# A change to a kernel

A Trainium2 kernel in Tile for eight cores. Each change is traced through the code before it is run; then its result is given, and at the end why.

## The inputs

From the reference program:

~~~python
kernel_name = 'mk_prb_d1_jaxref_r4_728603'
~~~

The reference program's inputs, by name, type and shape, before any split over the cores:

~~~text
L0_attn_x: bfloat16 [16, 1024, 256]
L0_attn_log_A: bfloat16 [256, 32]
L0_attn_B_w: bfloat16 [32, 256]
L0_attn_B_b: bfloat16 [32]
L0_attn_C_w: bfloat16 [32, 256]
L0_attn_C_b: bfloat16 [32]
L0_attn_D_skip: bfloat16 [256]
L0_attn_dt_w: bfloat16 [256, 256]
L0_attn_dt_b: bfloat16 [256]
L0_ffn_wg: bfloat16 [256, 8]
L0_ffn_w1: bfloat16 [8, 256, 1024]
L0_ffn_b1: bfloat16 [8, 1024]
L0_ffn_w2: bfloat16 [8, 1024, 256]
L0_ffn_b2: bfloat16 [8, 256]
~~~

## The kernel

This version passes the check below. Parts that the changes do not touch are left out, as marked.

~~~python
import numpy as np
import concourse.bass as bass
import concourse.tile as tile
from concourse import mybir
from concourse.kernels.custom_comms.mesh import tile_mesh_allgather_device
BF = mybir.dt.bfloat16
F32 = mybir.dt.float32
I32 = mybir.dt.int32
U32 = mybir.dt.uint32
ACTF = mybir.ActivationFunctionType
OP = mybir.AluOpType
AX = mybir.AxisListType
NCORE = 8
S = 1024
D = 256
NST = 32
E = 8
H = 1024
NT = 16
CAP = 4096
NSLOT_T = 39
NG = 4
GN = NST // NG
def input_shard_spec():
    return {"L0_attn_x": (("core_a", "core_b", "hbm"), None, None)}
def kernel(tc: tile.TileContext, ins: dict, outs: list) -> None:
    nc = tc.nc
# ... lines 28 to 34 stand in the diff
    iota8_d = nc.inline_tensor(np.arange(8, dtype=np.float32)[None, :], name="c_iota8")
    iotaj_d = nc.inline_tensor(
        np.repeat(np.arange(40, dtype=np.float32), 8)[None, :], name="c_iotaj"
    )
    before_d = nc.inline_tensor(np.tril(np.ones((8, 8), np.float32), -1), name="c_before")
    from contextlib import ExitStack
    with ExitStack() as stk:
        cst = stk.enter_context(tc.tile_pool(name="cst", bufs=1))
        big = stk.enter_context(tc.tile_pool(name="big", bufs=1))
        tmp = stk.enter_context(tc.tile_pool(name="tmp", bufs=2))
        rep = stk.enter_context(tc.tile_pool(name="rep", bufs=GN + 2))
        lop = stk.enter_context(tc.tile_pool(name="lop", bufs=3))
        ysp = stk.enter_context(tc.tile_pool(name="ysp", bufs=2 * NG + 1))
        ffp = stk.enter_context(tc.tile_pool(name="ffp", bufs=2))
        dr = stk.enter_context(tc.tile_pool(name="dr", bufs=1, space=bass.MemoryType.DRAM))
        psU = stk.enter_context(tc.psum_pool(name="psU", bufs=2))
        psY = stk.enter_context(tc.psum_pool(name="psY", bufs=1))
        psM = stk.enter_context(tc.psum_pool(name="psM", bufs=2))
# ... lines 53 to 67 stand in the diff
        nc.gpsimd.affine_select(
# ... lines 69 to 115 stand in the diff
        bcT = cst.tile([128, 2, 64], BF, name="bcT")
        pt = mtile([128, 2, D], BF)
        for k in range(2):
            for m in range(2):
                nc.tensor.transpose(pt[:, k, m * 128 : (m + 1) * 128], dtw[:, m, k * 128 : (k + 1) * 128], ident[:])
        nc.scalar.copy(wT[:], pt[:])
        pt = mtile([128, 2, 64], BF)
# ... lines 123 to 136 stand in the diff
            for i in range(lo, hi):
                st = tmp.tile([128, nc.vector.BN_STATS_DIM], F32, name="bnst", bufs=8)
                nc.vector.bn_stats(st[:], x_sb[:, i, :])
                sts.append(st)
            for i in range(lo, hi):
                nc.vector.bn_aggr(mv[:, i, :], sts[i - lo][:])
            lv = tmp.tile([128, 8], F32, name="lv")
            nc.scalar.activation(lv[:, 0 : hi - lo], mv[:, lo:hi, 1], ACTF.Ln, bias=eps[:])
            nc.scalar.activation(rstd[:, lo:hi], lv[:, 0 : hi - lo], ACTF.Exp, scale=-0.5)
        def normalise(lo, hi):
            for i in range(lo, hi):
                nc.vector.tensor_scalar(
                    xn[:, i, :], x_sb[:, i, :], mv[:, i, 0:1], rstd[:, i : i + 1], OP.subtract, OP.mult
                )
        def flip(dst, src, lo):
            p = mtile([128, 2, 512], BF)
            for k in range(2):
                for j in range(4):
                    nc.tensor.transpose(
                        p[:, k, j * 128 : (j + 1) * 128], src[:, lo + j, k * 128 : (k + 1) * 128], ident[:]
                    )
            nc.scalar.copy(dst[:, :, lo * 128 : (lo + 4) * 128], p[:])
        dt = big.tile([128, 2, NT * 128], F32, name="dt")
        wTok = big.tile([128, NT, D], BF, name="wTok")
        b_sb = big.tile([128, NT, NST], BF, name="b_sb")
        c_dram = [dr.tile([NST, S], BF, name="c_dram%d" % s) for s in range(2)]
        def proj_b(s, nb):
            pb = mtile([128, 4, NST])
            lo = s * 8 + nb * 4
            for j in range(4):
                for k in range(2):
                    nc.tensor.matmul(
                        pb[:, j, :],
                        lhsT=xnT[:, k, (lo + j) * 128 : (lo + j + 1) * 128],
                        rhs=bcT[:, k, 0:32],
                        start=k == 0,
                        stop=k == 1,
                    )
            nc.vector.tensor_tensor(
# ... lines 176 to 182 stand in the diff
                    nc.tensor.matmul(
                        pc[:],
                        lhsT=bcT[:, k, 32:64],
                        rhs=xnT[:, k, s * 1024 + nb * 512 : s * 1024 + (nb + 1) * 512],
# ... lines 187 to 196 stand in the diff
            for k in range(2):
                nc.tensor.matmul(
                    z[:], lhsT=wT[:, k, hf * 128 : (hf + 1) * 128], rhs=xnT[:, k, cols], start=k == 0, stop=k == 1
                )
            a = tmp.tile([128, 512], F32, name="sp_a")
            r = tmp.tile([128, 512], F32, name="sp_r")
            nc.scalar.activation(a[:], z[:], ACTF.Abs, bias=dtb_f[:, hf : hf + 1])
            if eng is nc.vector:
                nc.vector.tensor_scalar(r[:], z[:], dtb_f[:, hf : hf + 1], 0.0, OP.add, OP.max)
            else:
                nc.scalar.activation(r[:], z[:], ACTF.Relu, bias=dtb_f[:, hf : hf + 1])
            return a, r
        def dt_f(s, hf, nb, eng, a, r):
            cols = slice(s * 1024 + nb * 512, s * 1024 + (nb + 1) * 512)
            nc.scalar.activation(a[:], a[:], ACTF.Exp, scale=-1.0)
            nc.scalar.activation(a[:], a[:], ACTF.Ln, bias=1.0)
            eng.tensor_tensor(dt[:, hf, cols], r[:], a[:], OP.add)
            w = tmp.tile([128, 512], BF, name="w")
            eng.tensor_tensor(w[:], dt[:, hf, cols], xnT[:, hf, cols], OP.mult)
            return w
        def proj_w(s, hf, nb, w):
            p = mtile([128, 4, 128], BF)
            for j in range(4):
                nc.tensor.transpose(p[:, j, :], w[:, j * 128 : (j + 1) * 128], ident[:])
            lo = s * 8 + nb * 4
            nc.scalar.copy(wTok[:, lo : lo + 4, hf * 128 : (hf + 1) * 128], p[:])
        y_parts = {}
        reps = {}
        cost = {"P": 0.0, "D": 0.0}
        def rep_load(s, n):
            nc.sync.dma_start(
                out=reps[s, n][0][:],
                in_=c_dram[s][n : n + 1, :].partition_broadcast(128).rearrange("p o t -> p (o t)"),
            )
        def rep_tiles(s, n, load=True):
            cr = rep.tile([128, 1024], BF, name="cr")
            dg = rep.tile([128, 8, 128], BF, name="dg")
            nc.gpsimd.affine_select(
                out=dg[:],
                in_=b_sb[:, s * 8 : (s + 1) * 8, n : n + 1].to_broadcast([128, 8, 128]),
                pattern=[[0, 8], [1, 128]],
                compare_op=OP.is_equal,
                fill=0.0,
                base=0,
                channel_multiplier=-1,
            )
            cost["P"] += 1.05
            reps[s, n] = cr, dg
            if load:
# ... lines 246 to 253 left out
        for lo, hi in CUTS:
            units += [(1, NG - 1, hf, (NG - 1) * GN + q, lo, hi) for hf in range(2) for q in range(GN)]
            ends.append(len(units) - 1)
        NU = len(units)
        carry = cst.tile([128, 2 * GN], BF, name="carry")
        y_last = {}
        ab, uu, hh, hcs, ys_ps = {}, {}, {}, {}, {}
        def emit_a(i):
            s, g, hf, n, lo, hi = units[i]
            t = lop.tile([128, 1024], F32, name="ab", tag="abar", bufs=4)
            nc.scalar.activation(
                t[:, 0 : hi - lo], dt[:, hf, s * 1024 + lo : s * 1024 + hi], ACTF.Exp, scale=negA[:, hf, n : n + 1]
            )
            ab[i] = t
# ... lines 268 to 278 left out
                )
            uu[i] = u
        def emit_s(i):
            s, g, hf, n, lo, hi = units[i]
            w = hi - lo
            h = lop.tile([128, 1024], BF, name="h", tag="h", bufs=4)
            c = hf * GN + n % GN
            nc.vector.tensor_tensor_scan(
                h[:, 0:w], ab.pop(i)[:, 0:w], uu.pop(i)[:, 0:w],
                0.0 if lo == 0 else carry[:, c : c + 1], OP.mult, OP.add,
            )
            if hi < 1024:
                nc.vector.tensor_copy(carry[:, c : c + 1], h[:, w - 1 : w])
                cost["D"] += 0.06
            hh[i] = h
            cost["D"] += 0.06 + 2.133 * w / 1024
        def emit_h(i, eng):
            s, g, hf, n, lo, hi = units[i]
            w = hi - lo
            hc = lop.tile([128, 1024], BF, name="hc", tag="hc", bufs=4)
            eng.tensor_tensor(hc[:, 0:w], hh.pop(i)[:, 0:w], reps[s, n][0][:, lo:hi], OP.mult)
            hcs[i] = hc
        def emit_n(i):
            s, g, hf, n, lo, hi = units[i]
            q = n - g * GN
            w = hi - lo
            blocks = [(b, min(b + 512, w)) for b in range(0, w, 512)]
            if q == 0:
                ys_ps[0] = [psY.tile([128, 512], F32, name="y%d" % nb) for nb in range(len(blocks))]
            hc = hcs.pop(i)
            for nb, (b0, b1) in enumerate(blocks):
                nc.tensor.matmul(
                    ys_ps[0][nb][:, 0 : b1 - b0], lhsT=ident[:], rhs=hc[:, b0:b1],
                    start=q == 0, stop=q == GN - 1,
                )
            if q == GN - 1:
                ys = ysp.tile([128, 1024], BF, name="ys")
                for nb, (b0, b1) in enumerate(blocks):
                    nc.scalar.copy(ys[:, b0:b1], ys_ps[0][nb][:, 0 : b1 - b0])
                if w == 1024:
                    y_parts[s, hf, g] = ys
                else:
                    for j in range(lo // 128, hi // 128):
                        y_last[hf, j] = ys[:, j * 128 - lo : (j + 1) * 128 - lo]
        gate = cst.tile([128, NT, 2], F32, name="gate")
        slot = cst.tile([128, NT, 2], I32, name="slot")
        te = cst.tile([1, 40], I32, name="te")
        xd = dr.tile([40 * 128, D], BF, name="xd")
        od = dr.tile([40 * 128, D], BF, name="od")
# ... lines 328 to 338 stand in the diff
                in_=zero[:].unsqueeze(1).to_broadcast([128, 10, 1024]),
            )
            R["xT"] = big.tile([128, 2, NT * 128], BF, name="xT", tag="xT")
        def router_1():
            xT = R["xT"]
            pl = mtile([128, NT + 1, E])
            for j in range(NT):
                for k in range(2):
                    nc.tensor.matmul(
                        pl[:, j, :], lhsT=xT[:, k, j * 128 : (j + 1) * 128], rhs=wg[:, k, :], start=k == 0, stop=k == 1
# ... lines 349 to 354 stand in the diff
            t1 = r_tile("t1", sh)
            nc.vector.tensor_tensor(
                t1[:], mv[:, :, 0:1].to_broadcast(sh), cs[:].unsqueeze(1).to_broadcast(sh), OP.mult
            )
            nc.vector.tensor_tensor(lg[:], pl[:, 0:NT, :], t1[:], OP.subtract)
            nc.vector.tensor_tensor(lg[:], lg[:], rstd[:].unsqueeze(2).to_broadcast(sh), OP.mult)
            r_tile("mx", [128, NT, 8])
            r_tile("ix", [128, NT, 8], U32)
            cost["D"] += 0.9
        def router_2(lo):
            for j in range(lo, lo + 8):
                nc.vector.max(R["mx"][:, j, :], R["lg"][:, j, :])
            for j in range(lo, lo + 8):
                nc.vector.max_index(R["ix"][:, j, :], R["mx"][:, j, :], R["lg"][:, j, :])
            cost["D"] += 1.25
        def router_3():
            mx, ix = R["mx"], R["ix"]
            ed = r_tile("ed", [128, NT])
            nc.vector.tensor_tensor(ed[:], mx[:, :, 1], mx[:, :, 0], OP.subtract)
            nc.scalar.activation(ed[:], ed[:], ACTF.Exp)
            ixf = r_tile("ixf", [128, NT, 2])
            nc.vector.tensor_copy(ixf[:], ix[:, :, 0:2])
            mask = r_tile("mask", sh4, BF)
            for k in range(2):
                nc.vector.tensor_tensor(
# ... lines 380 to 388 stand in the diff
            nc.tensor.matmul(pp[:, 0, :, :].rearrange("p i c -> p (i c)"), lhsT=upper[:], rhs=mflat, start=True, stop=True)
            nc.tensor.matmul(pp[:, 1, :, :].rearrange("p i c -> p (i c)"), lhsT=ones[:], rhs=mflat, start=True, stop=True)
            tot = r_tile("tot", [128, NT, 2 * E])
            pre = r_tile("pre", sh4)
            nc.scalar.copy(tot[:], pp[:, 1, :, :])
# ... lines 394 to 400 stand in the diff
                nc.vector.tensor_copy(nx[:, 0:stp, :], cum[:, 0:stp, :])
                nc.vector.tensor_tensor(nx[:, stp:, :], cum[:, stp:, :], cum[:, : NT - stp, :], OP.add)
                cum = nx
            grand = r_tile("grand", [128, 2, E])
            nc.vector.tensor_copy(grand[:], cum[:, NT - 1, :].rearrange("p (k e) -> p k e", k=2))
            pref = pre[:].rearrange("p i k e -> p i (k e)")
            nc.vector.tensor_tensor(pref, pref, cum[:], OP.add)
            nc.vector.tensor_tensor(pref, pref, tot[:], OP.subtract)
            every = r_tile("every", [128, 8, 2 * E])
            tile_mesh_allgather_device(
                tc, every[:], grand[:].rearrange("p k e -> p (k e)"), "R p f -> S p R f", replica_groups=groups
            )
            cost["D"] += 2.3
        def router_5():
            grand, pre, mask = R["grand"], R["pre"], R["mask"]
            ne = r_tile("ne", [128, E])
            nc.vector.tensor_tensor(ne[:], grand[:, 0, :], grand[:, 1, :], OP.add)
            nc.vector.tensor_scalar(ne[:], ne[:], 127.0, None, OP.add)
            nti = r_tile("nti", [128, E], I32)
            nc.vector.tensor_copy(nti[:], ne[:])
            nc.vector.tensor_single_scalar(nti[:], nti[:], 7, OP.arith_shift_right)
            ntf = r_tile("ntf", [128, E])
            nc.vector.tensor_copy(ntf[:], nti[:])
            one8 = r_tile("one8", [128, E])
            nc.vector.memset(one8[:], 1.0)
            inc = r_tile("inc", [128, E])
            nc.vector.tensor_tensor_scan(inc[:], one8[:], ntf[:], 0.0, OP.mult, OP.add)
            off = r_tile("off", [128, 2, E])
            nc.vector.tensor_tensor(off[:, 0, :], inc[:], ntf[:], OP.subtract)
            nc.vector.tensor_scalar(off[:, 0, :], off[:, 0, :], 128.0, None, OP.mult)
            nc.vector.tensor_tensor(off[:, 1, :], off[:, 0, :], grand[:, 0, :], OP.add)
            t2 = tmp.tile(sh4, F32, name="t2", tag="cum0", bufs=1)
            nc.vector.tensor_tensor(t2[:], pre[:], off[:].unsqueeze(1).to_broadcast(sh4), OP.add)
            nc.vector.tensor_tensor(t2[:], t2[:], mask[:], OP.mult)
# ... lines 435 to 442 stand in the diff
            nc.vector.tensor_copy(te[:], tef[:])
            cost["D"] += 3.0
        scattered = []
        def scatter(j):
            for k in range(2):
                w = nc.gpsimd.indirect_dma_start(
                    out=xd[:, :],
                    out_offset=bass.IndirectOffsetOnAxis(ap=slot[:, j, k : k + 1].bitcast(U32), axis=0),
                    in_=xn[:, j, :],
                    in_offset=None,
                )
                tc.declare_no_dep(w.ins, group="scatter", reason="the slots of two scatters differ")
                tc.add_to_no_dep_group("scatter", w.ins)
                scattered.append(w)
# ... lines 457 to 463 stand in the diff
                gp[:].rearrange("p k e -> p (k e)"), tv[:].rearrange("p r c -> p c r"), axis=AX.X, op=OP.add
            )
            all0 = r_tile("all0", [128, E])
            nc.vector.tensor_reduce(all0[:], every[:, :, 0:E].rearrange("p r e -> p e r"), axis=AX.X, op=OP.add)
            nc.vector.tensor_tensor(gp[:, 1, :], gp[:, 1, :], all0[:], OP.add)
            nc.vector.tensor_tensor(pre[:], pre[:], gp[:].unsqueeze(1).to_broadcast(sh4), OP.add)
            nc.vector.tensor_tensor(pre[:], pre[:], mask[:], OP.mult)
            loc = r_tile("loc", [128, NT, 2])
            nc.vector.tensor_reduce(loc[:], pre[:], axis=AX.X, op=OP.add)
            nc.vector.tensor_scalar(loc[:], loc[:], float(CAP), None, OP.is_lt)
            nc.vector.tensor_tensor(gate[:, :, 0], den[:], loc[:, :, 0], OP.mult)
            nc.vector.tensor_tensor(ed[:], ed[:], den[:], OP.mult)
# ... lines 476 to 518 stand in the diff
                start=True, stop=False, skip_group_check=True,
            )
            for c in range(4):
                for k in range(2):
# ... lines 523 to 536 stand in the diff
                nc.tensor.matmul(p[:], lhsT=hT[:, c, :], rhs=w2s[:, c, :], start=False, stop=c == 7)
            o = ffp.tile([128, D], BF, name="o_sb")
            nc.scalar.copy(o[:], p[:])
            nc.sync.dma_start(out=od[j * 128 : (j + 1) * 128, :], in_=o[:])
        of = {}
# ... lines 542 to 566 stand in the diff
                nc.tensor.matmul(
                    p[:, hf * 128 : (hf + 1) * 128], lhsT=xnT[:, hf, i * 128 : (i + 1) * 128], rhs=diagD[:, hf, :],
                    start=False, stop=False, skip_group_check=True,
                )
            for hf in range(2):
                for g in gs:
                    nc.tensor.matmul(
                        p[:, hf * 128 : (hf + 1) * 128],
                        lhsT=y_parts[s, hf, g][:, j * 128 : (j + 1) * 128],
                        rhs=ident[:],
                        start=False, stop=hf == 1 and g == gs[-1], skip_group_check=True,
                    )
            nc.scalar.copy(of[s][:, j, :], p[:])
        def experts(i, more):
            s, j = divmod(i, 8)
            p = mtile([128, D])
            if more:
                nc.tensor.matmul(p[:], lhsT=ident[:], rhs=of[s][:, j, :], start=True, stop=False, skip_group_check=True)
            for k in range(2):
                go, dgt = gath.pop((i, k))
                nc.tensor.matmul(
                    p[:], lhsT=dgt[:], rhs=go[:], start=k == 0 and not more, stop=k == 1, skip_group_check=True
                )
            nc.scalar.copy(of[s][:, j, :], p[:])
        def total_last(j):
            p = mtile([128, D])
            nc.tensor.matmul(p[:], lhsT=ident[:], rhs=of[1][:, j, :], start=True, stop=False, skip_group_check=True)
            for hf in range(2):
                nc.tensor.matmul(
                    p[:, hf * 128 : (hf + 1) * 128],
                    lhsT=y_last[hf, j],
                    rhs=ident[:],
                    start=False, stop=hf == 1, skip_group_check=True,
                )
            nc.scalar.copy(of[1][:, j, :], p[:])
        def send(s, pr):
            every = ffp.tile([128, NCORE, 2 * D], BF, name="every", tag="w12")
            tile_mesh_allgather_device(
                tc, every[:], of[s][:, 2 * pr : 2 * pr + 2, :].rearrange("p j d -> p (j d)"),
                "R p f -> S p R f", replica_groups=groups,
            )
            o4 = out[:, :, :].rearrange("(r s) (j p) d -> s j p r d", s=2, p=128)
            for q in range(2):
                nc.sync.dma_start(out=o4[s, 2 * pr + q], in_=every[:, :, q * D : (q + 1) * D])
        ET = mybir.EngineType
        todo = {}
# ... lines 613 to 647 stand in the diff
                    ws[hf, nb] = dt_f(1, hf, nb, nc.gpsimd, *dt_z(1, hf, nb, nc.gpsimd))
                    cost["P"] += 2.5
                at(steps, dt1)
                at(steps + 4, lambda hf=hf, nb=nb: proj_w(1, hf, nb, ws.pop((hf, nb))))
                steps += 4
        at(steps + 2, proj_b, 1, 0)
# ... lines 654 to 676 stand in the diff
            for pr in range(lo // 256, hi // 256):
                at(e + 3, send, 1, pr)
        with tc.manual_schedule(engines={ET.PE, ET.Activation, ET.DVE, ET.Pool}):
            V = nc.vector
# ... lines 681 to 686 stand in the diff
            flip(xnT, xn, 4)
            proj_b(0, 0)
            proj_w(0, 0, 0, w00)
            z01 = dt_z(0, 0, 1, V)
            proj_b(0, 1)
            w01 = dt_f(0, 0, 1, V, *z01)
            for n in range(GN):
                rep_tiles(0, n, load=False)
            emit_a(0)
            proj_w(0, 0, 1, w01)
            emit_u(0)
            emit_a(1)
            proj_c(0)
            for n in range(GN):
                rep_load(0, n)
            emit_u(1)
            emit_a(2)
            cost["P"] = 4.0
            cost["D"] = 0.0
            late = []
            lag = []
            for i in range(NU):
                w = (units[i][5] - units[i][4]) / 1024
                emit_s(i)
                for fn in late:
                    fn()
                late = []
                if cost["P"] + 2.08 * w <= cost["D"] + 1.0:
                    emit_h(i, nc.gpsimd)
                    cost["P"] += 0.07 + 2.01 * w
# ... lines 717 to 724 stand in the diff
                    emit_u(i + 2)
                q = i % (2 * GN)
                nxt = i // (2 * GN) + 1
                if nxt < 2 * NG:
                    s2, g2 = divmod(nxt, NG)
                    if 5 <= q < 7:
# ... lines 731 to 737 stand in the diff
            emit_n(NU - 2)
            emit_n(NU - 1)
            for i in sorted(todo):
                for fn, args in todo[i]:
                    fn(*args)
~~~

## The check

Each version is built for the chip and then run in the instruction-level simulator with its race detector on. The run must end, and the outputs must be finite and agree with the reference within bounds. A version can fail by a data race, a semaphore race, a deadlock, NaN or inf, wrong values, a read of memory that it has not written, or a refusal by the build. The simulator fills memory that was never written with NaN and refuses most reads of bytes that still belong to an earlier tile. Tile gives a tile its slot at its first write; tiles of one tag take their slots in the order in which the code first writes them, while other ready work may be reordered; a deadlock over slots is found when the kernel is built.

## Change 1, to the kernel above

~~~diff
--- before.py
+++ after.py
@@ -28,7 +28,6 @@
     x = ins["L0_attn_x"]
     out = outs[0]
     groups = [list(range(NCORE))]
-    upper_d = nc.inline_tensor(np.triu(np.ones((128, 128), np.float32), 1), name="c_upper")
     sel_d = nc.inline_tensor(
         np.kron(np.eye(8, dtype=np.float32), np.ones((1, 128), np.float32)), name="c_sel"
     )
@@ -53,15 +52,47 @@
         def mtile(shape, dt=F32):
             return psM.tile(shape, dt, name="m", tag="m")
         nc.scalar.preload_act_table_set("natural_log_exp_and_others")
-        x_sb = big.tile([128, NT, D], BF, name="x_sb")
-        for s in range(2):
-            for q in range(2):
-                eng = nc.sync if q == 0 else nc.scalar
-                lo = s * 8 + q * 4
-                eng.dma_start(
-                    out=x_sb[:, lo : lo + 4, :],
-                    in_=x[s, q * 512 : (q + 1) * 512, :].rearrange("(i p) d -> p i d", p=128),
-                )
+        x_sb = big.tile([128, NT, D], BF, name="x_sb", tag="x_sb")
+        def load_x(eng, s, q):
+            lo = s * 8 + q * 4
+            eng.dma_start(
+                out=x_sb[:, lo : lo + 4, :],
+                in_=x[s, q * 512 : (q + 1) * 512, :].rearrange("(i p) d -> p i d", p=128),
+            )
+        load_x(nc.sync, 0, 0)
+        dtw = tmp.tile([128, 2, D], BF, name="dtw", bufs=1)
+        nc.scalar.dma_start(out=dtw[:], in_=ins["L0_attn_dt_w"][:, :].rearrange("(k p) d -> p k d", p=128))
+        load_x(nc.scalar, 0, 1)
+        bcw = tmp.tile([64, D], BF, name="bcw", bufs=1)
+        nc.scalar.dma_start(out=bcw[0:32, :], in_=ins["L0_attn_B_w"][:, :])
+        nc.scalar.dma_start(out=bcw[32:64, :], in_=ins["L0_attn_C_w"][:, :])
+        dtb = cst.tile([128, 2], BF, name="dtb")
+        nc.sync.dma_start(out=dtb[:], in_=ins["L0_attn_dt_b"][:].rearrange("(k p) -> p k", p=128))
+        logA = tmp.tile([128, 2, NST], BF, name="logA", bufs=1)
+        nc.sync.dma_start(out=logA[:], in_=ins["L0_attn_log_A"][:, :].rearrange("(k p) n -> p k n", p=128))
+        bb = cst.tile([128, NST], BF, name="bb")
+        nc.sync.dma_start(
+            out=bb[:],
+            in_=ins["L0_attn_B_b"][:].rearrange("(o n) -> o n", o=1).partition_broadcast(128).rearrange("p o n -> p (o n)"),
+        )
+        cb = cst.tile([32, 1], BF, name="cb")
+        nc.sync.dma_start(out=cb[:], in_=ins["L0_attn_C_b"][:].rearrange("(p o) -> p o", o=1))
+        load_x(nc.sync, 1, 0)
+        load_x(nc.sync, 1, 1)
+        wg = cst.tile([128, 2, E], BF, name="wg")
+        nc.sync.dma_start(out=wg[:], in_=ins["L0_ffn_wg"][:, :].rearrange("(k p) e -> p k e", p=128))
+        dsk = cst.tile([128, 2], BF, name="dsk")
+        nc.sync.dma_start(out=dsk[:], in_=ins["L0_attn_D_skip"][:].rearrange("(k p) -> p k", p=128))
+        iota8 = cst.tile([128, 8], F32, name="iota8")
+        nc.sync.dma_start(out=iota8[:], in_=iota8_d[0:1, :].partition_broadcast(128).rearrange("p o e -> p (o e)"))
+        iotaj = cst.tile([1, 40, 8], BF, name="iotaj")
+        nc.gpsimd.memset(iotaj[:], 0.0)
+        pid = nc.sync.partition_id()
+        before = cst.tile([128, 8], F32, name="before")
+        nc.sync.dma_start(
+            out=before[:],
+            in_=before_d[bass.ds(pid, 1), :].partition_broadcast(128).rearrange("p o e -> p (o e)"),
+        )
         ones = cst.tile([128, 128], BF, name="ones")
         nc.gpsimd.memset(ones[:], 1.0)
         ident = cst.tile([128, 128], BF, name="ident")
@@ -69,47 +100,25 @@
             out=ident[:], in_=ones[:], pattern=[[1, 128]], compare_op=OP.is_equal, fill=0.0, base=0, channel_multiplier=-1
         )
         upper = cst.tile([128, 128], BF, name="upper")
-        nc.gpsimd.dma_start(out=upper[:], in_=upper_d[:, :])
+        nc.gpsimd.affine_select(
+            out=upper[:], in_=ones[:], pattern=[[1, 128]], compare_op=OP.is_gt, fill=0.0, base=0, channel_multiplier=-1
+        )
         sel = cst.tile([128, 1024], BF, name="sel")
-        nc.vector.memset(sel[:], 0.0)
+        nc.gpsimd.memset(sel[:], 0.0)
         nc.gpsimd.dma_start(out=sel[0:8, :], in_=sel_d[:, :])
-        iota8 = cst.tile([128, 8], F32, name="iota8")
-        nc.sync.dma_start(out=iota8[:], in_=iota8_d[0:1, :].partition_broadcast(128).rearrange("p o e -> p (o e)"))
-        iotaj = cst.tile([1, 40, 8], F32, name="iotaj")
-        nc.sync.dma_start(out=iotaj[:], in_=iotaj_d[0:1, :].rearrange("o (j e) -> o j e", e=8))
-        pid = nc.sync.partition_id()
-        before = cst.tile([128, 8], F32, name="before")
-        nc.sync.dma_start(
-            out=before[:],
-            in_=before_d[bass.ds(pid, 1), :].partition_broadcast(128).rearrange("p o e -> p (o e)"),
-        )
-        dtw = tmp.tile([128, 2, D], BF, name="dtw", bufs=1)
-        nc.scalar.dma_start(out=dtw[:], in_=ins["L0_attn_dt_w"][:, :].rearrange("(k p) d -> p k d", p=128))
-        bcw = tmp.tile([64, D], BF, name="bcw", bufs=1)
-        nc.scalar.dma_start(out=bcw[0:32, :], in_=ins["L0_attn_B_w"][:, :])
-        nc.scalar.dma_start(out=bcw[32:64, :], in_=ins["L0_attn_C_w"][:, :])
-        wg = cst.tile([128, 2, E], BF, name="wg")
-        nc.sync.dma_start(out=wg[:], in_=ins["L0_ffn_wg"][:, :].rearrange("(k p) e -> p k e", p=128))
-        dtb = cst.tile([128, 2], BF, name="dtb")
-        nc.sync.dma_start(out=dtb[:], in_=ins["L0_attn_dt_b"][:].rearrange("(k p) -> p k", p=128))
-        dsk = cst.tile([128, 2], BF, name="dsk")
-        nc.sync.dma_start(out=dsk[:], in_=ins["L0_attn_D_skip"][:].rearrange("(k p) -> p k", p=128))
-        cb = cst.tile([32, 1], BF, name="cb")
-        nc.sync.dma_start(out=cb[:], in_=ins["L0_attn_C_b"][:].rearrange("(p o) -> p o", o=1))
-        bb = cst.tile([128, NST], BF, name="bb")
-        nc.sync.dma_start(
-            out=bb[:],
-            in_=ins["L0_attn_B_b"][:].rearrange("(o n) -> o n", o=1).partition_broadcast(128).rearrange("p o n -> p (o n)"),
-        )
-        logA = tmp.tile([128, 2, NST], BF, name="logA", bufs=1)
-        nc.sync.dma_start(out=logA[:], in_=ins["L0_attn_log_A"][:, :].rearrange("(k p) n -> p k n", p=128))
+        nc.gpsimd.dma_start(out=iotaj[:], in_=iotaj_d[0:1, :].rearrange("o (j e) -> o j e", e=8))
         negA = cst.tile([128, 2, NST], F32, name="negA")
-        nc.scalar.activation(negA[:], logA[:], ACTF.Exp)
-        nc.gpsimd.tensor_scalar(negA[:], negA[:], -1.0, None, OP.mult)
         dtb_f = cst.tile([128, 2], F32, name="dtb_f")
         nc.gpsimd.tensor_copy(dtb_f[:], dtb[:])
         cb_f = cst.tile([32, 1], F32, name="cb_f")
-        nc.gpsimd.tensor_copy(cb_f[:], cb[:])
+        dsk_f = cst.tile([128, 2], F32, name="dsk_f")
+        diagD = cst.tile([128, 2, 128], BF, name="diagD")
+        def late_consts():
+            nc.gpsimd.tensor_copy(cb_f[:], cb[:])
+            nc.gpsimd.tensor_scalar(negA[:], negA[:], -1.0, None, OP.mult)
+            nc.gpsimd.tensor_copy(dsk_f[:], dsk[:])
+            for k in range(2):
+                nc.gpsimd.tensor_scalar(diagD[:, k, :], ident[:], dsk_f[:, k : k + 1], None, OP.mult)
         eps = cst.tile([128, 1], F32, name="eps")
         nc.vector.memset(eps[:], 1e-5)
         wT = cst.tile([128, 2, D], BF, name="wT")
@@ -123,14 +132,9 @@
         for k in range(2):
             nc.tensor.transpose(pt[:, k, :], bcw[:, k * 128 : (k + 1) * 128], ident[0:64, 0:64])
         nc.scalar.copy(bcT[:], pt[:])
-        diagD = cst.tile([128, 2, 128], BF, name="diagD")
-        dsk_f = cst.tile([128, 2], F32, name="dsk_f")
-        nc.gpsimd.tensor_copy(dsk_f[:], dsk[:])
-        for k in range(2):
-            nc.gpsimd.tensor_scalar(diagD[:, k, :], ident[:], dsk_f[:, k : k + 1], None, OP.mult)
         mv = cst.tile([128, NT, 2], F32, name="mv")
         rstd = cst.tile([128, NT], F32, name="rstd")
-        xn = big.tile([128, NT, D], BF, name="xn")
+        xn = big.tile([128, NT, D], BF, name="xn", tag="xn")
         xnT = big.tile([128, 2, NT * 128], BF, name="xnT")
         def stats(lo, hi):
             sts = []
@@ -176,7 +180,6 @@
                 b_sb[:, lo : lo + 4, :], pb[:], bb[:].unsqueeze(1).to_broadcast([128, 4, NST]), OP.add
             )
         def proj_c(s):
-            c_sb = tmp.tile([32, 1024], BF, name="c_sb", bufs=1)
             for nb in range(2):
                 pc = mtile([32, 512])
                 for k in range(2):
@@ -187,10 +190,9 @@
                         start=k == 0,
                         stop=k == 1,
                     )
-                nc.scalar.activation(
-                    c_sb[:, nb * 512 : (nb + 1) * 512], pc[:], ACTF.Identity, bias=cb_f[:, 0:1]
-                )
-            nc.sync.dma_start(out=c_dram[s][:, :], in_=c_sb[:])
+                c_sb = tmp.tile([32, 512], BF, name="c_sb", tag="w")
+                nc.scalar.activation(c_sb[:], pc[:], ACTF.Identity, bias=cb_f[:, 0:1])
+                nc.sync.dma_start(out=c_dram[s][:, nb * 512 : (nb + 1) * 512], in_=c_sb[:])
         def dt_z(s, hf, nb, eng):
             cols = slice(s * 1024 + nb * 512, s * 1024 + (nb + 1) * 512)
             z = mtile([128, 512])
@@ -328,11 +330,11 @@
         R = {}
         sh = [128, NT, E]
         sh4 = [128, NT, 2, E]
-        def r_tile(name, shape, dt_=F32):
-            R[name] = tmp.tile(shape, dt_, name="r_" + name, bufs=1)
+        def r_tile(name, shape, dt_=F32, tag=None):
+            R[name] = tmp.tile(shape, dt_, name="r_" + name, tag=tag or "r_" + name, bufs=1)
             return R[name]
         def router_0():
-            zero = ffp.tile([128, 1024], BF, name="zero", tag="hT")
+            zero = ffp.tile([128, 1024], BF, name="zero", tag="hT", bufs=3)
             nc.gpsimd.memset(zero[:], 0.0)
             nc.sync.dma_start(
                 out=xd[:, :].rearrange("(a p b) d -> p a (b d)", p=128, b=4),
@@ -349,6 +351,9 @@
                     )
             for k in range(2):
                 nc.tensor.matmul(pl[:, NT, :], lhsT=ones[:], rhs=wg[:, k, :], start=k == 0, stop=k == 1)
+            R["pl"] = pl
+        def router_1b():
+            pl = R["pl"]
             cs = r_tile("cs", [128, E])
             nc.vector.tensor_copy(cs[:], pl[:, NT, :])
             lg = r_tile("lg", sh)
@@ -380,9 +385,6 @@
                     mask[:, :, k, :], iota8[:].unsqueeze(1).to_broadcast(sh),
                     ixf[:, :, k : k + 1].to_broadcast(sh), OP.is_equal,
                 )
-            den = r_tile("den", [128, NT])
-            nc.vector.tensor_scalar(den[:], ed[:], 1.0, None, OP.add)
-            nc.vector.reciprocal(den[:], den[:])
             pp = mtile([128, 2, NT, 2 * E])
             R["pp"] = pp
             mflat = mask[:].rearrange("p i k e -> p (i k e)")
@@ -394,7 +396,10 @@
             nc.scalar.copy(pre[:].rearrange("p i k e -> p i (k e)"), pp[:, 0, :, :])
             cost["D"] += 1.0
         def router_4():
-            tot, pre = R["tot"], R["pre"]
+            tot, pre, ed = R["tot"], R["pre"], R["ed"]
+            den = r_tile("den", [128, NT])
+            nc.vector.tensor_scalar(den[:], ed[:], 1.0, None, OP.add)
+            nc.vector.reciprocal(den[:], den[:])
             cum = tot
             for lv, stp in enumerate((1, 2, 4, 8)):
                 nx = tmp.tile([128, NT, 2 * E], F32, name="cum%d" % (lv % 2), tag="cum%d" % (lv % 2), bufs=1)
@@ -435,8 +440,10 @@
             slf = r_tile("slf", [128, NT, 2])
             nc.vector.tensor_reduce(slf[:], t2[:], axis=AX.X, op=OP.add)
             nc.vector.tensor_copy(slot[:], slf[:])
-            tge = r_tile("tge", [1, 40, 8])
-            nc.vector.tensor_tensor(tge[:], iotaj[:], inc[0:1, :].unsqueeze(1).to_broadcast([1, 40, 8]), OP.is_ge)
+            incb = r_tile("incb", [1, E], BF)
+            nc.vector.tensor_copy(incb[:], inc[0:1, :])
+            tge = r_tile("tge", [1, 40, 8], BF, tag="r_tot")
+            nc.vector.tensor_tensor(tge[:], iotaj[:], incb[0:1, :].unsqueeze(1).to_broadcast([1, 40, 8]), OP.is_ge)
             tef = r_tile("tef", [1, 40])
             nc.vector.tensor_reduce(tef[:], tge[:], axis=AX.X, op=OP.add)
             nc.vector.tensor_scalar(tef[:], tef[:], 7.0, None, OP.min)
@@ -457,7 +464,7 @@
             cost["P"] += 1.95
         def router_6():
             every, pre, mask, ed, den = (R[k] for k in ("every", "pre", "mask", "ed", "den"))
-            tv = r_tile("tv", [128, 8, 2 * E])
+            tv = r_tile("tv", [128, 8, 2 * E], tag="r_t1")
             nc.vector.tensor_tensor(tv[:], every[:], before[:].unsqueeze(2).to_broadcast([128, 8, 2 * E]), OP.mult)
             gp = r_tile("gp", [128, 2, E])
             nc.vector.tensor_reduce(
@@ -476,43 +483,56 @@
             nc.vector.tensor_tensor(gate[:, :, 1], ed[:], loc[:, :, 1], OP.mult)
             cost["D"] += 1.8
         w1, b1, w2, b2 = (ins["L0_ffn_" + k] for k in ("w1", "b1", "w2", "b2"))
-        bias_t = [cst.tile([128, 128 + D], BF, name="bias%d" % k) for k in range(2)]
+        bias_t = [cst.tile([128, 128 + D], BF, name="bias%d" % k) for k in range(4)]
         for t in bias_t:
-            nc.vector.memset(t[:], 0.0)
+            nc.gpsimd.memset(t[:], 0.0)
         row0 = cst.tile([128, 128], BF, name="row0")
-        nc.vector.memset(row0[:], 0.0)
-        nc.vector.memset(row0[0:1, :], 1.0)
+        nc.gpsimd.memset(row0[:], 0.0)
+        nc.gpsimd.memset(row0[0:1, :], 1.0)
         F = {}
         def ffn_load(j):
             ev = nc.sync.value_load(te[0:1, j : j + 1], min_val=0, max_val=7)
-            w12 = ffp.tile([128, 4096], BF, name="w12", tag="w12")
+            if j % 4 < 2:
+                w12 = ffp.tile([128, 4096], BF, name="w12", tag="w12")
+            else:
+                w12 = big.tile([128, 4096], BF, name="w12", tag="xn" if j % 4 == 2 else "x_sb")
             w1s = w12[:, 0:2048].rearrange("p (k h) -> p k h", k=2)
             w2s = w12[:, 2048:4096].rearrange("p (k d) -> p k d", k=8)
             nc.sync.dma_start(out=w1s, in_=w1[bass.ds(ev, 1), :, :].rearrange("o (k p) h -> p (o k) h", p=128))
             nc.sync.dma_start(out=w2s, in_=w2[bass.ds(ev, 1), :, :].rearrange("o (k p) d -> p (o k) d", p=128))
-            bs = bias_t[j % 2]
+            bs = bias_t[j % 4]
             nc.sync.dma_start(out=bs[0:8, 0:128], in_=b1[bass.ds(ev, 1), :].rearrange("o (k p) -> (o k) p", p=128))
             nc.sync.dma_start(out=bs[0:1, 128:], in_=b2[bass.ds(ev, 1), :])
-            xg = ffp.tile([128, D], BF, name="xg")
-            rd = nc.sync.dma_start(out=xg[:], in_=xd[j * 128 : (j + 1) * 128, :])
+            F[j] = [w1s, w2s, bs]
+        G = {}
+        def ffn_rows(p):
+            n = min(2, NSLOT_T - 2 * p)
+            xg = ffp.tile([128, 2, D], BF, name="xg", bufs=2)
+            rd = nc.sync.dma_start(
+                out=xg[:, 0:n, :], in_=xd[2 * p * 128 : (2 * p + n) * 128, :].rearrange("(a p) d -> p a d", p=128)
+            )
             for w in scattered:
                 tc.add_manual_dep(
                     rd.ins, w.ins.name,
                     mybir.DependencyInfo(mybir.DependencyClass.Sync, mybir.DependencyReason.DATA),
                     reason="rows of the slots",
                 )
-            F[j] = [w1s, w2s, bs, xg]
-        def ffn_flip(j):
-            xg = F[j][3]
-            p = mtile([128, 2, 128], BF)
-            for k in range(2):
-                nc.tensor.transpose(p[:, k, :], xg[:, k * 128 : (k + 1) * 128], ident[:])
-            xgT = ffp.tile([128, 2, 128], BF, name="xgT")
-            nc.scalar.copy(xgT[:], p[:])
-            hT = ffp.tile([128, 8, 128], BF, name="hT")
-            F[j] += [xgT, hT]
+            G[p] = xg
+        def ffn_flip(p):
+            xg = G[p]
+            n = min(2, NSLOT_T - 2 * p)
+            t = mtile([128, 2, 2, 128], BF)
+            for a in range(n):
+                for k in range(2):
+                    nc.tensor.transpose(t[:, a, k, :], xg[:, a, k * 128 : (k + 1) * 128], ident[:])
+            xgT = ffp.tile([128, 2, 2, 128], BF, name="xgT", bufs=2)
+            nc.scalar.copy(xgT[:, 0:n], t[:, 0:n])
+            G[p] = xgT
         def ffn_up(j, q):
-            w1s, w2s, bs, xg, xgT, hT = F[j]
+            if q == 0:
+                F[j].append(ffp.tile([128, 8, 128], BF, name="hT", bufs=3))
+            w1s, w2s, bs, hT = F[j]
+            xgT = G[j // 2]
             p = mtile([128, 4, 128])
             nc.tensor.matmul(
                 p[:].rearrange("p a b -> p (a b)"), lhsT=bs[:, 0:128], rhs=sel[:, q * 512 : (q + 1) * 512],
@@ -523,14 +543,14 @@
                     nc.tensor.matmul(
                         p[:, c, :],
                         lhsT=w1s[:, k, (q * 4 + c) * 128 : (q * 4 + c + 1) * 128],
-                        rhs=xgT[:, k, :],
+                        rhs=xgT[:, j % 2, k, :],
                         start=False,
                         stop=k == 1 and c == 3,
                         skip_group_check=True,
                     )
             nc.scalar.activation(hT[:, q * 4 : (q + 1) * 4, :], p[:], ACTF.Relu)
         def ffn_down(j):
-            w1s, w2s, bs, xg, xgT, hT = F.pop(j)
+            w1s, w2s, bs, hT = F.pop(j)
             p = mtile([128, D])
             nc.tensor.matmul(p[:], lhsT=row0[:], rhs=bs[:, 128:], start=True, stop=False)
             for c in range(8):
@@ -542,25 +562,30 @@
         gath = {}
         def gather(i):
             for k in range(2):
-                go = ffp.tile([128, D], BF, name="go", bufs=6)
+                go = ffp.tile([128, D], BF, name="go", bufs=4)
                 nc.gpsimd.indirect_dma_start(
                     out=go[:],
                     out_offset=None,
                     in_=od[:, :],
                     in_offset=bass.IndirectOffsetOnAxis(ap=slot[:, i, k : k + 1].bitcast(U32), axis=0),
                 )
-                dgt = ffp.tile([128, 128], BF, name="dgt", bufs=6)
+                dgt = ffp.tile([128, 128], BF, name="dgt", bufs=4)
                 nc.scalar.activation(dgt[:], ident[:], ACTF.Copy, scale=gate[:, i, k : k + 1])
                 gath[i, k] = go, dgt
             cost["P"] += 1.95
         def begin():
             both = big.tile([128, 2, 8, D], BF, name="both", tag="xT")
             of[0], of[1] = both[:, 0, :, :], both[:, 1, :, :]
+        xs = {}
+        def load_again(i):
+            s, j = divmod(i, 8)
+            xs[i] = ffp.tile([128, D], BF, name="xs")
+            nc.sync.dma_start(out=xs[i][:], in_=x[s, j * 128 : (j + 1) * 128, :])
         def stem(i, more):
             s, j = divmod(i, 8)
             gs = range(NG) if s == 0 else range(NG - 1)
             p = mtile([128, D])
-            nc.tensor.matmul(p[:], lhsT=ident[:], rhs=x_sb[:, i, :], start=True, stop=False, skip_group_check=True)
+            nc.tensor.matmul(p[:], lhsT=ident[:], rhs=xs.pop(i)[:], start=True, stop=False, skip_group_check=True)
             if more:
                 nc.tensor.matmul(p[:], lhsT=ident[:], rhs=of[s][:, j, :], start=False, stop=False, skip_group_check=True)
             for hf in range(2):
@@ -613,35 +638,40 @@
         def at(i, fn, *args):
             todo.setdefault(i, []).append((fn, args))
         R0 = 6
-        F0 = R0 + 28
+        F0 = R0 + 30
         ws = {}
-        def dt0(nb):
-            ws["h", nb] = dt_f(0, 1, nb, nc.vector, *dt_z(0, 1, nb, nc.vector))
+        def z0(nb):
+            ws["z", nb] = dt_z(0, 1, nb, nc.vector)
+        def f0(nb):
+            ws["h", nb] = dt_f(0, 1, nb, nc.vector, *ws.pop(("z", nb)))
         def w0(nb):
             proj_w(0, 1, nb, ws.pop(("h", nb)))
-        at(0, dt0, 0)
-        at(1, w0, 0)
-        at(1, dt0, 1)
-        at(2, w0, 1)
+        at(0, z0, 0)
+        at(1, f0, 0)
+        at(1, z0, 1)
+        at(2, w0, 0)
+        at(2, f0, 1)
+        at(3, w0, 1)
         at(3, stats, 8, 12)
         at(4, stats, 12, 16)
         at(4, normalise, 8, 12)
         at(5, normalise, 12, 16)
-        at(R0 + 1, flip, xnT, xn, 8)
-        at(R0 + 2, flip, xnT, xn, 12)
         at(R0, router_0)
         for q in range(4):
             at(R0 + 1 + q, lambda q=q: flip(R["xT"], x_sb, q * 4))
         at(R0 + 5, router_1)
-        at(R0 + 6, router_2, 0)
-        at(R0 + 7, router_2, 8)
-        at(R0 + 8, router_3)
-        at(R0 + 9, router_4)
-        at(R0 + 11, router_5)
+        at(R0 + 6, flip, xnT, xn, 8)
+        at(R0 + 6, router_1b)
+        at(R0 + 7, router_2, 0)
+        at(R0 + 8, router_2, 8)
+        at(R0 + 8, flip, xnT, xn, 12)
+        at(R0 + 9, router_3)
+        at(R0 + 10, router_4)
+        at(R0 + 12, router_5)
         for j in range(NT):
-            at(R0 + 12 + (j * 4) // 5, scatter, j)
-        at(R0 + 14, router_6)
-        steps = F0 - 3
+            at(R0 + 13 + (j * 4) // 5, scatter, j)
+        at(R0 + 16, router_6)
+        steps = F0 - 4
         for hf in range(2):
             for nb in range(2):
                 def dt1(hf=hf, nb=nb):
@@ -654,23 +684,27 @@
         at(steps + 3, proj_b, 1, 1)
         at(steps + 3, proj_c, 1)
         for j in range(NSLOT_T):
-            f = F0 + (3 * j) // 2
-            at(f - 2, ffn_load, j)
-            at(f - 1, ffn_flip, j)
-            at(f, ffn_up, j, 0)
-            at(f, ffn_up, j, 1)
-            at(f + 1, ffn_down, j)
-        G0 = F0 + (3 * NSLOT_T) // 2 + 3
+            f = 4 * F0 + 7 * j
+            if j % 2 == 0:
+                at(f // 4 - 4, ffn_rows, j // 2)
+                at(f // 4 - 2, ffn_flip, j // 2)
+            at(f // 4 - 3, ffn_load, j)
+            at(f // 4, ffn_up, j, 0)
+            at((f + 3) // 4, ffn_up, j, 1)
+            at((f + 8) // 4, ffn_down, j)
+        G0 = F0 + (7 * NSLOT_T) // 4 + 3
         at(66, begin)
         for j in range(8):
+            at(65 + j, load_again, j)
             at(67 + j, stem, j, False)
-        for j in range(NT):
-            at(G0 + j, gather, j)
-            at(G0 + j + 3, experts, j, j < 8)
         for pr in range(4):
             at(G0 + 8 + 3 * pr, send, 0, pr)
         for j in range(8):
-            at(115 + j, stem, 8 + j, True)
+            at(112 + j // 2, load_again, 8 + j)
+            at(114 + j // 2, stem, 8 + j, False)
+        for j in range(NT):
+            at(G0 + j, gather, j)
+            at(G0 + j + 3, experts, j, True)
         for (lo, hi), e in zip(CUTS, ends):
             for j in range(lo // 128, hi // 128):
                 at(e + 3, total_last, j)
@@ -681,6 +715,8 @@
             stats(0, 4)
             normalise(0, 4)
             flip(xnT, xn, 0)
+            nc.scalar.activation(negA[:], logA[:], ACTF.Exp)
+            late_consts()
             stats(4, 8)
             normalise(4, 8)
             w00 = dt_f(0, 0, 0, V, *dt_z(0, 0, 0, V))
@@ -717,8 +753,6 @@
                 else:
                     late.append(lambda i=i: emit_h(i, nc.vector))
                     cost["D"] += 0.07 + 0.54 * w
-                if i + 3 < NU:
-                    emit_a(i + 3)
                 if i >= 2:
                     emit_n(i - 2)
                 if i + 2 < NU:
@@ -731,7 +765,12 @@
                         rep_tiles(s2, g2 * GN + q - 5)
                     elif 9 <= q < 15:
                         rep_tiles(s2, g2 * GN + q - 7)
-                for fn, args in todo.pop(i, []):
+                work = todo.pop(i, [])
+                for fn, args in work[:1]:
+                    fn(*args)
+                if i + 3 < NU:
+                    emit_a(i + 3)
+                for fn, args in work[1:]:
                     fn(*args)
             for fn in late:
                 fn()
~~~

### Trace

1. The hunks in order.
 - `upper` comes from an `affine_select` instead of a DMA.
 - The constants load in another order. `x_sb` and `xn` get tags in `big`. `iotaj` becomes BF with a memset and a casting DMA. `negA`, `cb_f` and `diagD` are filled later, `negA` by an activation and then negated by `late_consts`, the others by `late_consts`.
 - `c_sb` becomes two half tiles under tag `w` (tmp, 2 slots).
 - `r_tile` takes a tag: `tge` goes to `r_tot`, `tv` to `r_t1`. `router_1` is split, `den` moves, `incb` is new.
 - FFN: four `bias_t`, `w12` over the tags `w12`, `xn` and `x_sb`, row tiles in pairs, `hT` with 3 slots.
 - Gather: `go` and `dgt` go from `bufs=6` to `bufs=4`.
 - `load_again` feeds `stem` through `xs` (2 slots).
 - Steps are renumbered, stems 8 to 15 move, and `emit_a(i+3)` moves behind the first work item.

2. `upper`: with pattern +1 and multiplier -1, the value is column minus partition. `is_gt` keeps the strict upper triangle, which equals `np.triu(...,1)`. `ones` is memset earlier on Pool. Closed.

3. `iotaj`: the source is F32 and the destination BF, on `nc.gpsimd.dma_start`. The Trainium skill's DMA page places casts on that queue. The values 0 to 39, and `inc` at most 39 or 40, are exact in bf16. The memset and the DMA write one tile, so Tile orders them.

4. Late constants: is `negA` read before it is negated? `nc.scalar.activation(negA[:], logA[:], ACTF.Exp)` and `late_consts()` follow the first flip. `emit_a(0)` and `proj_c(0)` come later in the code. `diagD` is first read by `stem` at step 67. Each reader comes after its writer.

5. Tag `w`: w00 is written and flipped by `proj_w`, then w01 likewise, then the two `c_sb` halves, each drained by its own DMA. In the loop, `f0(0)` is at 1, `w0(0)` then `f0(1)` at 2, and `w0(1)` at 3. The late group has dt1 at 32, 36, 40 and 44, `proj_w` at 36 to 48, and `proj_c(1)` at 51. Two slots suffice.

6. Router tags. `tot` is last read in `router_4` (`pref - tot`) and `tge` is written in `router_5`; 640 bytes fit the 1024. `t1` is last read in `router_1b`, and `tv` is 512 bytes as `t1` is. `pl` is held from step 11 to 12 while `flip(xnT, xn, 8)` takes the other `m` slot; both are evacuated at 12. `ed` is read for `den` in `router_4`, before `router_6` multiplies it. Closed.

7. `w12` over `xn` and `x_sb`. F0 = 36, f = 144 + 7j, load at f//4 - 3.
 - j=0 loads at 33, j=2 at 36, j=3 at 38. The last scatter reads `xn` at 19 + 12 = 31, and the `x_sb` flips end at 10. `stem` now reads `xs`.
 - j=4 loads at 40, and `ffn_down(0)` is at 152//4 = 38. j=6 loads at 43, and down(2) is at 41. `bias_t[j % 4]` follows the same spacing.
 - j=38: f = 410, load 99, down 104. The sends that take tag `w12` start at 115. Order holds.

8. `xs`: loads 0 to 7 at 65+j, stems at 67+j. At step 67, `stem(0)` was registered before `load_again(2)`. Loads 8 and 9 are at 112, 10 and 11 at 113, and stems 8 and 9 at 114. Load 10 waits for stem 8, but it sits on the sync queue, which is not in the manual set, and stem 8 needs only load 8. No cycle from this tile alone.

9. Gathers. G0 = 36 + 273//4 + 3 = 36 + 68 + 3 = 107. `gather(j)` is at 107+j and `experts(j)` at 110+j. Each gather takes two `go` and two `dgt`; the slots are now 4, so gather(j) takes the slots of gather(j-2). Those are read last by experts(j-2), at step 108+j, one step after gather(j) in the code. With 6 slots it was experts(j-3), listed before gather(j) in the same step. Is the forward wait harmless?
 - gather(2), step 109: `dgt` on Activation waits for the `experts(0)` matmul on PE at 110. PE before that has emit_n(108) and emit_u(112). hc(108) is issued at step 108, or as a late item at 109 on DVE's next turn, and the `ab` for these scans was issued on Activation by step 107. experts(0) takes an `m` slot whose evacuation is earlier. It passes, only stalled.
 - gather(3) to gather(5), with experts(1) to experts(3) at 111 to 113: one `m` tile per step, and the slot wanted was evacuated by an Activation copy issued before the waiting `dgt`. These also pass.

10. Step 113 onward, j=6. Registration order puts stems before experts, so step 114 runs stem 8, stem 9, load_again 12 and 13, experts(4), gather(7). Step 113 ran experts(3), then gather(6).
 - The `m` tag has `bufs=2` in psM. Order of tiles: experts(3) slot X, stem 8 slot Y, stem 9 slot X, experts(4) slot Y.
 - experts(4) therefore needs stem 8's evacuation, `nc.scalar.copy(of[s][:, j, :], p[:])`, on Activation.
 - Activation is in `manual_schedule(engines={ET.PE, ET.Activation, ET.DVE, ET.Pool})`, so it keeps code order. That copy stands behind gather(6)'s `nc.scalar.activation(dgt[:], ident[:], ACTF.Copy, ...)` of step 113.
 - That activation is the first write of dgt(6,0). The four slots hold gathers 4 and 5, and dgt(4,0) frees only when the experts(4) matmul `lhsT=dgt[:]` has read it.
 - So dgt(6,0) waits for experts(4), experts(4) for stem 8's copy, and the copy for dgt(6,0). Could the moved `emit_a` break it? It comes after stem 8 in step 114, on the same queue, so it does not.
 - Could experts(4) go before the stems on PE? PE is manual too, and tiles of tag `m` are written in code order. The cycle stands.

11. Pool: gather(6)'s `go` waits for experts(4) as well, and closes the same ring a second way. Before the change the slots of gather(6) were freed by experts(3) at step 113, so no ring existed.

12. The remaining moves. Stems 8 and 9 at 114 read `y_parts[1, hf, 2]`, whose last unit 111 has emit_n at 113, before them. `total_last` starts at 130 or later, after experts(15) at 125. Both are in order. `emit_u` is left out, but no link of the ring passes through it.

13. Weighing: the tag reuses and constants close. The `bufs=4` gather tiles, with two stems per step ahead of the experts, give a fixed cycle among Activation, PE and the slots of `dgt` and `m`, the same on every schedule that keeps the manual order. The forecast is a deadlock over slots, found at the build.

Verdict before the run: it deadlocks (chance of passing: 5 in 100).

### Result

The version deadlocked.

~~~text
concourse.bass_interp.DeadlockException: Deadlock detected!
Tile go_5465 (needed by I-5468, InstDMACopy from kernel.py::566) is waiting for a slot of tag 'go' (without tag= or offset=, a tile's tag is its name) of pool 'ffp' (bufs=4); all of that tag's slots are held by go_5392, go_5398, go_5427, go_5433.
Tile dgt_5469 (needed by I-5470, InstActivation from kernel.py::573) is waiting for a slot of tag 'dgt' (without tag= or offset=, a tile's tag is its name) of pool 'ffp' (bufs=4); all of that tag's slots are held by dgt_5396, dgt_5402, dgt_5431, dgt_5437.
Tile m_5517 (needed by I-5518, InstMatmult from kernel.py::609) is waiting for a slot of tag 'm' (without tag= or offset=, a tile's tag is its name) of pool 'psM' (bufs=2); all of that tag's slots are held by m_5489, m_5502.
Tile xs_5513 (needed by I-5514, InstDMACopy from kernel.py::583) is waiting for a slot of tag 'xs' (without tag= or offset=, a tile's tag is its name) of pool 'ffp' (bufs=2); all of that tag's slots are held by xs_5454, xs_5458.
If the tiles on a line above must be live at the same time, raise bufs= for their tag or give some of them another tag.
Core 0, ins I-5473, InstRegisterMove from kernel.py::566 deadlocked waiting for instruction I-5468, InstDMACopy from kernel.py::566 to start in instruction I-5473
Core 0, ins I-5474, InstDMACopy from kernel.py::566 deadlocked waiting for instruction I-5473, InstRegisterMove from kernel.py::566 to start in instruction I-5474
Core 0, ins I-5476, InstActivation from kernel.py::573 deadlocked waiting for instruction I-5470, InstActivation from kernel.py::573 to start in instruction I-5476
Core 0, ins I-5499, InstTensorCopy from kernel.py::604 deadlocked waiting for instruction I-5476, InstActivation from kernel.py::573 to start in instruction I-5499
Core 0, ins I-5501, InstActivation from kernel.py::266 deadlocked waiting for instruction I-5499, InstTensorCopy from kernel.py::604 to start in instruction I-5501
[cut]
~~~

## Trying a fix

Step 10 found this ring: `go_5465` and `dgt_5469` are gather(6), `m_5517` is experts(4), and `m_5489` and `m_5502` are stems 8 and 9. With `bufs=4`, experts(j-2) must precede gather(j); `G0 + j + 2` registers it first in the same step.

~~~diff
--- before.py
+++ after.py
@@ -705,5 +705,5 @@
         for j in range(NT):
             at(G0 + j, gather, j)
-            at(G0 + j + 3, experts, j, True)
+            at(G0 + j + 2, experts, j, True)
         for (lo, hi), e in zip(CUTS, ends):
             for j in range(lo // 128, hi // 128):
~~~

Every gather then takes `go` and `dgt` slots whose readers stand earlier in code order. Stem 8 at 114 precedes experts(8) at 117, stem 15 at 117 precedes experts(15) at 124, and `total_last` starts at 130 or later. No space is added. The remaining risk is a later fault hidden by the build's stop, such as `load_again(10)` waiting for stem 8, or a race; both look unlikely. Chance of passing: 82 in 100.

The patched version passed the check.

The run confirms that registering `experts` one step earlier breaks the ring, with `bufs=4` and the other hunks kept; it tested no hunk alone and was not on a chip. The patch cures the fault and gives up one step of lead: a gather now stands two steps ahead of its `experts`, not three. "`total_last` starts at 130 or later" rests partly on the left-out `CUTS`. The printed lines show no other place that must be mended. The try's "must precede" is too strict: gathers 2 to 5 got their slots although the freeing `experts` stood one step behind them.

## Why change 1 failed

On manually ordered queues a tile allocated ahead of its consumer is safe if the reader that frees its slot, and all that this reader needs, stand earlier in code order, or if nothing that reader needs stands behind the waiting write. The first half comes from `bufs` and the step distance; the second fails once stems run between the wait and the freeing `experts`.

Before the change the first half held. With three gathers' worth of slots and a distance of three steps, `experts(j-3)` was listed ahead of `gather(j)` in the same step. With two gathers' worth of slots, a distance of two steps makes it hold again; so would the wider `bufs` at three.

On a chip. The build stops while the instructions are being ordered, so no program exists and nothing reaches a chip.

The trace in hindsight. Step 10 decided it and holds. False: step 11, "closes the same ring a second way". The `go` wait holds Pool, and I-5473 and I-5474 queue behind it, but the ring runs through Activation, PE and `m`. Before experts(4), PE needs emit_n(112), whose `emit_h` is issued at 112 or as a late DVE item at 113, ahead of gather(6); no printed link leads from `go` to the stem copy. Step 11 also misplaces the earlier version: there F0 was 34 and G0 was 34 + 58 + 3 = 95, so experts(3) and gather(6) both stood at step 101, not 113. The result settles step 9's doubt: the holders are two gathers, fitting 4 and 5, so gathers 2 to 5 got their slots. The `xs` line fits load 12 waiting for stem 10, a bystander, as step 8 leaned; the patched version leaves the loads and stems where they were and passes.

To carry over. When a change lowers `bufs` for tiles allocated ahead of their consumer on a manually ordered engine, or puts other work between such a write and the consumer that frees its slot, find which consumer call frees each slot, and check that nothing this consumer needs, PSUM slots included, sits behind the waiting write on that same engine.
